# A change to a kernel

A Trainium2 kernel in Tile. Each change is traced through the code before it is run; then its result is given, and at the end why.

## The inputs

From the reference program:

~~~python
kernel_name = 'mk_xattn_ffn_d4_seqx_r4_756ab0'
~~~

The reference program's inputs, by name, type and shape:

~~~text
x: float32 [16, 256, 256]
ctx_2048: float32 [16, 256, 512]
itok_Bx1_68_817: int32 [16, 1]
mask_BxS2_if0: int32 [16, 256]
mask_BxS2_ik0: int32 [16, 256]
mask_BxS2_fk1: float32 [16, 256]
L0_xattn_b: float32 [256]
L0_ffn_router_w: float32 [256, 8]
L0_ffn_w1: float32 [8, 256, 1024]
L0_ffn_w2: float32 [8, 1024, 256]
L0_ffn_bias: float32 [1, 1, 256]
L1_xattn_W_in: float32 [256, 256]
L1_xattn_b_in: float32 [256]
L1_xattn_g_res: float32 [256]
L1_xattn_g_init: float32 [512]
L1_ffn_gate_w: float32 [8, 256]
L1_ffn_w_gate: float32 [8, 256, 352]
L1_ffn_w_up: float32 [8, 256, 352]
L1_ffn_w_down: float32 [8, 352, 256]
L1_ffn_sw_gate: float32 [256, 352]
L1_ffn_sw_up: float32 [256, 352]
L1_ffn_sw_down: float32 [352, 256]
L1_ffn_shared_gate_w: float32 [1, 256]
L2_xattn_b: float32 [1]
L2_ffn_n1_w: float32 [256]
L2_ffn_n2_w: float32 [256]
L2_ffn_wq: float32 [256, 256]
L2_ffn_wk: float32 [256, 256]
L2_ffn_wv: float32 [256, 256]
L2_ffn_wo: float32 [256, 256]
L2_ffn_qn_w: float32 [16]
L2_ffn_kn_w: float32 [16]
L2_ffn_gate_w: float32 [4, 256]
L2_ffn_e0_up: float32 [512, 256]
L2_ffn_e0_down: float32 [256, 512]
L2_ffn_e1_w1: float32 [512, 256]
L2_ffn_e1_w2: float32 [512, 256]
L2_ffn_e1_down: float32 [256, 512]
L2_ffn_e2_l1: float32 [512, 256]
L2_ffn_e2_l2: float32 [512, 512]
L2_ffn_e2_l3: float32 [512, 512]
L2_ffn_e2_l4: float32 [256, 512]
L2_ffn_e3_down: float32 [256, 256]
L2_ffn_e3_up: float32 [512, 256]
L2_ffn_e3_out: float32 [256, 512]
L3_xattn_W_src: float32 [512, 512]
L3_xattn_b_src: float32 [512]
L3_xattn_W_tgt: float32 [256, 256]
L3_xattn_b_tgt: float32 [256]
L3_xattn_W_out: float32 [256, 512]
L3_xattn_b_out: float32 [256]
L3_ffn_weight: float32 [256, 256]
L3_ffn_bias: float32 [256]
~~~

## The kernel

This version passes the check below. Parts that the changes do not touch are left out, as marked.

~~~python
import math
from contextlib import ExitStack
import concourse.bass as bass
import concourse.tile as tile
from concourse import mybir, bass_isa
from concourse.masks import make_identity
from concourse._compat import with_exitstack
F32 = mybir.dt.float32
BF16 = mybir.dt.bfloat16
I32 = mybir.dt.int32
U32 = mybir.dt.uint32
AF = mybir.ActivationFunctionType
# ... lines 13 to 16 left out
P = 128
# ... lines 18 to 22 left out
BLK = 256
NBLK = (2 * B * S + 8 * (BLK - 1)) // BLK
MASKED = 2.0 ** 100
# ... lines 26 to 29 left out
def tile_kernel(ctx: ExitStack, tc: tile.TileContext, a, out):
    nc = tc.nc
    V, A, G, T = nc.vector, nc.scalar, nc.gpsimd, nc.tensor
# ... lines 33 to 51 left out
    ident_bf = ct([P, P], "ident_bf", BF16)
    V.tensor_copy(ident_bf, ident)
# ... lines 54 to 60 left out
    for c in range(2):
        for j in range(4):
            for k in range(3):
                G.affine_select(
                    selw[:, c, :], selw[:, c, :], [[0, P]], ALU.not_equal, 1.0,
                    base=-(32 * j + 2 * k + c), channel_multiplier=1,
# ... lines 67 to 71 left out
    G.iota(iota, [[1, 256]], base=0, channel_multiplier=0, allow_small_or_imprecise_dtypes=True)
    desc = ct([P, 8], "desc")
    G.iota(desc, [[-1, 8]], base=8, channel_multiplier=0, allow_small_or_imprecise_dtypes=True)
    def row_bc(ap, n, name, pool=const):
        t = pool.tile([P, n], F32, name=name, tag=name)
        dma(t, ap.unsqueeze(0).to_broadcast([P, n]))
# ... lines 78 to 86 left out
    REG = B * S
# ... lines 88 to 94 left out
    G.iota(steps1, [[BLK, B]], base=0, channel_multiplier=0, allow_small_or_imprecise_dtypes=True)
    before = ct([P, P], "before")
    V.memset(before, 1.0)
    G.affine_select(before, before, [[1, P]], ALU.is_gt, 0.0, base=0, channel_multiplier=-1)
# ... lines 99 to 104 left out
    vd3 = [keep.tile([P, 2, D], F32, name=f"vd3{b}") for b in range(B)]
    turn = [0]
    def evac(dst, src, scale=None, on=None):
        turn[0] ^= 1
        if turn[0] if on is None else on is V:
            if scale is None:
                V.tensor_copy(dst, src)
            else:
                V.tensor_scalar(dst, src, scale, None, ALU.mult)
        else:
            if scale is None:
                A.copy(dst, src)
            else:
                A.activation(dst, src, AF.Copy, scale=scale)
    def rsqrt(dst, src, mul, add, n):
        t = small(n, f"rsq{n}")
        G.tensor_scalar(t, src, mul, add, ALU.mult, ALU.add)
        G.tensor_tensor(dst, t, neghalf[:, :n], ALU.pow)
    def rsqrt_newton(y, x, u):
        V.tensor_scalar(y.bitcast(I32), x.bitcast(I32), 1, None, ALU.logical_shift_right)
        V.tensor_scalar(y.bitcast(I32), y.bitcast(I32), -1, 0x5F3759DF, ALU.mult, ALU.add)
        for _ in range(3):
            V.tensor_tensor(u, y, y, ALU.mult)
            V.scalar_tensor_tensor(u, u, -0.5, x, ALU.mult, ALU.mult)
            V.scalar_tensor_tensor(y, u, 1.5, y, ALU.add, ALU.mult)
    def ln_stats(b, premul=1.0):
        mv = sm.tile([P, 2, 2], F32, name="mv", tag="mv")
        for t in range(2):
            st = small(6, "bnst")
            V.bn_stats(st, xs[b][:, t, :])
            V.bn_aggr(mv[:, t, :], st)
        r = small(2, "lnr")
        rsqrt(r, mv[:, :, 1], premul, premul * 1e-5, 2)
        return mv, r
    def normed(dst, b, t, mv, r, split=None):
        src = xs[b][:, t, :]
        if split:
            src = src.rearrange("p (h d) -> p h d", d=split)
        V.tensor_scalar(dst, src, mv[:, t, 0:1], r[:, t : t + 1], ALU.subtract, ALU.mult)
    def rms_of_normed(mv, r, eps):
        q = small(2, "rmsq")
        G.tensor_tensor(q, r, r, ALU.mult)
        G.tensor_tensor(q, q, mv[:, :, 1], ALU.mult)
        rr = small(2, "rmsr")
        rsqrt(rr, q, 1.0, eps, 2)
        return rr
    def transposed(dst, src, scale=None, on=None):
        p = ptr().rearrange("p (c t) -> p c t", c=2)
        for c in range(2):
            for t in range(2):
                T.transpose(p[:, c, t * P : (t + 1) * P], src[:, t, c * P : (c + 1) * P], ident)
        if scale is None:
            evac(dst, p, on=on)
        else:
            for c in range(2):
                evac(dst[:, c, :], p[:, c, :], scale[:, c : c + 1], on=on)
    at = [None]
    ring = [None]
    def rings(pool, bufs):
        def tile_():
            return pool.tile([P, 512], F32, name="big", tag="big", bufs=bufs)
        return tile_
    def score_max(cp, t, QT, KT, n, put, mask=None, causal=False):
        nk = P * (t + 1) if causal else S
        sc = [pmm().rearrange("p (i k) -> p i k", i=2) for j in range(4)]
        if mask is not None:
            for j in range(4):
                mask(sc[j], j, t)
        for i in range(2):
            c = 2 * cp + i
            for j in range(4):
                rows = slice(32 * j, 32 * j + n)
                T.matmul(
                    sc[j][:, i, :nk], lhsT=QT[rows, c, t * P : (t + 1) * P], rhs=KT[rows, c, :nk],
                    start=(mask is None), stop=True, skip_group_check=(mask is not None),
                )
        for j in range(4):
            put(j, sc[j][:, :, :nk])
    def probs(cp, kc, QT, KT, n, bias, scale, minus=None, mask=None, causal=False):
        q0 = kc * P if causal else 0
# ... lines 185 to 191 stand in the diff
                for j in range(4):
                    rows = slice(32 * j, 32 * j + 32)
                    T.matmul(sc[j][:, i, :], lhsT=sel[rows, i, :], rhs=minus[rows, :], start=True, stop=False)
            for j in range(4):
                rows = slice(32 * j, 32 * j + n)
                T.matmul(
                    sc[j][:, i, :], lhsT=KT[rows, c, kc * P : (kc + 1) * P], rhs=QT[rows, c, q0:],
                    start=(minus is None and mask is None), stop=True, skip_group_check=(mask is not None),
                )
        pT = []
        for j in range(4):
            e = ring[0]().rearrange("p (i q) -> p i q", i=2)
            A.activation(e[:, :, q0:], sc[j], AF.Exp, bias=bias, scale=scale)
            pT.append(e)
        return pT
    def weighted(O, cp, kc, pT, lhsT, causal=False):
        q0 = kc * P if causal else 0
        for i in range(2):
            for j in range(4):
                T.matmul(
                    O[32 * j : 32 * j + 32, i, q0:], lhsT=lhsT(kc, 8 * cp + 4 * i + j), rhs=pT[j][:, i, q0:],
                    start=(kc == 0 and i == 0), stop=(kc == 1), skip_group_check=True, tile_position=(0, 32 * j),
                )
    def heads_transposed(dst, src, h0, on=None, scale=None):
        p = ptr().rearrange("p (c q) -> p c q", c=4)
        for c in range(4):
            T.transpose(p[:, c, :], src[:, h0 + 4 * c : h0 + 4 * c + 4, :].rearrange("p h d -> p (h d)"), ident)
        evac(dst, p, scale, on=on)
    def normalized(t, O, dst):
        rec = small(16, "rec16")
        V.reciprocal(rec, O[:, :, 16])
        V.tensor_tensor(dst, O[:, :, :16], rec.unsqueeze(2).to_broadcast([P, 16, 16]), ALU.mult)
    nmp = []
    for i in range(2):
        m = ct([P, 2, 4, 32], f"nmp{i}", BF16)
        V.memset(m, 0.0)
        nmp.append(m)
    class Heads32:
        def __init__(self, b, QT, KT, val, maskrow, bias, scale, less, uT):
            self.b, self.QT, self.KT, self.val, self.maskrow = b, QT, KT, val, maskrow
            self.bias, self.scale, self.less, self.uT = bias, scale, less, uT
            self.m = sm.tile([P, 2, 4, 2], F32, name="max32", tag="max32")
            self.pT, self.sum = {}, {}
        def maxima(self, t):
            def mask(sc, j, t):
                one = slice(32 * j, 32 * j + 1)
                T.matmul(
                    sc, lhsT=ones_bf[one, :], rhs=self.maskrow[one, :].unsqueeze(1).to_broadcast([1, 2, S]),
                    start=True, stop=False, skip_group_check=True, tile_position=(32 * j, 0),
                )
            def put(j, sc):
                V.tensor_reduce(self.m[:, t, j, :], sc, AX.X, ALU.max, negate=True)
            score_max(0, t, self.QT, self.KT, 32, put, mask)
        def split(self):
            nm = nmp[self.b % 2]
            m = self.m
            if self.less is not None:
                V.tensor_scalar(m, m, self.less, None, ALU.subtract)
            rest = sm.tile([P, 2, 4, 2], F32, name="rest32", tag="rest32")
            V.tensor_copy(nm[:, :, :, 0:2], m)
            V.tensor_tensor(rest, m, nm[:, :, :, 0:2], ALU.subtract)
            V.tensor_copy(nm[:, :, :, 2:4], rest)
            V.tensor_tensor(nm[:, :, :, 4:6], rest, nm[:, :, :, 2:4], ALU.subtract)
        def turned(self):
            nm = nmp[self.b % 2]
            p = ptr()
            for t in range(2):
                T.matmul(
                    p[:, t * P : (t + 1) * P], lhsT=nm[:, t].rearrange("p j c -> p (j c)"), rhs=ident_bf,
                    start=True, stop=True,
                )
            self.minus = at[0].tile([P, S], BF16, name="minus", tag="minus")
            A.copy(self.minus, p[:, :S])
        def exps(self, kc):
            self.pT[kc] = probs(0, kc, self.QT, self.KT, 32, self.bias(kc), self.scale, self.minus)
        def added(self, j):
            r = self.sum[j] = ring[0]().rearrange("p (i q) -> p i q", i=2)
            G.tensor_tensor(r, self.pT[0][j], self.pT[1][j], ALU.add)
        def values(self, i):
            p = pacc().rearrange("p (k q) -> p k q", k=2)
            for k in range(2):
                for kc in range(1 if k and self.sum else 2):
                    for j in range(4):
                        h = 4 * i + j
                        T.matmul(
# ... lines 277 to 279 left out
                            start=(kc == 0 and k == 0), stop=(kc == 1 or bool(k and self.sum)), skip_group_check=True,
                            tile_position=(0, 32 * j),
# ... lines 282 to 285 left out
        def sums(self):
            p = ptr()[:, :S]
            for i in range(2):
                for kc in range(2):
                    for j in range(4):
                        T.matmul(
                            p[32 * j : 32 * j + 32, :], lhsT=onesel[:, i, :], rhs=self.pT[kc][j][:, i, :],
                            start=(i == 0 and kc == 0), stop=(i == 1 and kc == 1), skip_group_check=True, tile_position=(0, 32 * j),
# ... lines 294 to 296 left out
        def weighed(self, i):
            if i == 0:
                self.p = pacc().rearrange("p (i q) -> p i q", i=2)
            for kc in range(2):
                for j in range(4):
                    h = 4 * i + j
                    T.matmul(
                        self.p[32 * j : 32 * j + 32, i, :], lhsT=self.val[:, kc, 32 * h : 32 * h + 32], rhs=self.pT[kc][j][:, i, :],
                        start=(kc == 0 and i == 0), stop=(kc == 1), skip_group_check=True, tile_position=(0, 32 * j),
# ... lines 306 to 313 left out
    def softmax(dst, lg, n, E):
        m = small(n, f"smm{n}", bufs=2)
        V.tensor_reduce(m, lg, AX.X, ALU.max)
        V.tensor_tensor(dst, lg, m.unsqueeze(2).to_broadcast([P, n, E]), ALU.subtract)
        A.activation(dst, dst, AF.Exp)
        V.tensor_reduce(m, dst, AX.X, ALU.add)
        V.reciprocal(m, m)
        V.tensor_tensor(dst, dst, m.unsqueeze(2).to_broadcast([P, n, E]), ALU.mult)
    def top2(pr, n, E, ohs, ms):
        cand = sm.tile([P, n, E], F32, name=f"cand{n}", tag=f"cand{n}", bufs=2)
        cm = small(n, f"cm{n}", bufs=2)
        dbc = desc[:, 8 - E :].unsqueeze(1).to_broadcast([P, n, E])
        for k in range(2):
            V.tensor_reduce(ms[k], pr, AX.X, ALU.max)
            V.tensor_tensor(cand, pr, ms[k].unsqueeze(2).to_broadcast([P, n, E]), ALU.is_equal)
            V.tensor_tensor(cand, cand, dbc, ALU.mult)
            V.tensor_reduce(cm, cand, AX.X, ALU.max)
            V.tensor_tensor(ohs[k], cand, cm.unsqueeze(2).to_broadcast([P, n, E]), ALU.is_equal)
# ... lines 332 to 343 left out
    with ExitStack() as l01:
# ... lines 345 to 365 left out
        with ExitStack() as l0:
# ... lines 367 to 372 left out
            dma(bk, a["L0_b"].unsqueeze(0).to_broadcast([B, S]))
# ... lines 374 to 378 left out
            V.tensor_scalar(bias, iota[:B], lens, -1.0e12, ALU.is_ge, ALU.mult)
# ... lines 380 to 385 left out
            G.iota(eoff, [[CAP, 8]], base=0, channel_multiplier=0, allow_small_or_imprecise_dtypes=True)
# ... lines 387 to 406 left out
            def load(b):
# ... lines 408 to 410 left out
                for j in range(4):
# ... lines 412 to 415 left out
                    dma(KT[32 * j + 16 : 32 * j + 17, :, :], biasd[b : b + 1, :].unsqueeze(1).to_broadcast([1, 4, S]))
# ... lines 417 to 424 left out
                if 6 <= b < 6 + (NBLK * BLK + 1023) // 1024:
                    rows = xslots[(b - 6) * 1024 : min((b - 5) * 1024, NBLK * BLK), :]
                    dma(rows.rearrange("(p r) d -> p (r d)", p=P), zero[:, : rows.shape[0] * 2])
# ... lines 428 to 443 left out
            def maxima(b, u):
                t, cp = u // 2, u % 2
                def put(j, sc):
                    V.tensor_reduce(qps[b][t][:, 8 * cp + j : 8 * cp + j + 5 : 4, 17], sc, AX.X, ALU.max, negate=True)
# ... lines 448 to 497 left out
            def slots(b):
# ... lines 499 to 518 left out
                V.tensor_scalar(late, slot, float(CAP), float(16 * CAP), ALU.is_ge, ALU.mult)
                V.tensor_tensor(oh4, oh4, eoff.unsqueeze(1).to_broadcast([P, 2 * n, 8]), ALU.mult)
# ... lines 521 to 568 left out
        G.iota(iop, [[P, 2]], base=0, channel_multiplier=1, allow_small_or_imprecise_dtypes=True)
# ... lines 570 to 573 left out
        for c in range(2):
            G.affine_select(tri[:, c, :], tri[:, c, :], [[1, S]], ALU.is_ge, 0.0, base=-P * c, channel_multiplier=-1)
            for k in range(14):
                G.affine_select(
                    decay[:, c, :], decay[:, c, :], [[1, S]], ALU.not_equal,
                    math.exp(-SSM_EPS) * (-math.expm1(-SSM_EPS)) ** k, base=-P * c - k, channel_multiplier=-1,
# ... lines 580 to 583 left out
        def cumulated(dst, src):
            for lc in range(2):
# ... lines 586 to 588 left out
                V.tensor_scalar(dst[:, lc, :], p[:, :B], -1.0, None, ALU.add)
# ... lines 590 to 631 left out
        def patch_scan(b):
# ... lines 633 to 638 left out
            V.tensor_tensor(dep, p, b_in.unsqueeze(1).to_broadcast([P, 2, D]), ALU.add)
            p = ptr()
            for lc in range(2):
                T.transpose(p[:, lc * P : (lc + 1) * P], plug[:, lc, b : b + 1].to_broadcast([P, P]), ident)
# ... lines 643 to 688 left out
        with ExitStack() as l1:
# ... lines 690 to 726 left out
            def depool(b):
                dep, take, hT = deps.pop(b), takes.pop(b), hT1.pop(b)
                p = pmm().rearrange("p (t d) -> p t d", t=2)
                for t in range(2):
                    tok = slice(t * P, (t + 1) * P)
# ... lines 732 to 854 left out
            V.tensor_tensor(
                big, total.unsqueeze(2).to_broadcast([P, 8, B]),
                steps1.unsqueeze(1).to_broadcast([P, 8, B]), ALU.is_gt,
# ... lines 858 to 870 left out
            V.tensor_tensor(earlier, earlier, first.unsqueeze(1).to_broadcast([P, NT, 8]), ALU.add)
# ... lines 872 to 878 left out
            V.tensor_tensor(
                past, upto[i][:1].unsqueeze(1).to_broadcast([1, NBLK, 8]),
                iota[:1, :NBLK].unsqueeze(2).to_broadcast([1, NBLK, 8]), ALU.is_le,
# ... lines 882 to 915 left out
                transposed(x, xi1.pop(n), on=A)
                xi1[n] = x
            def block_up(n):
                x, (wg, wu, _) = xi1.pop(n), W[n]
                pg, pu, p2 = (pmm().rearrange("p (i t) -> p i t", i=2) for _ in range(3))
                for p, w in ((pg, wg), (pu, wu)):
                    for i in range(2):
                        for c in range(2):
                            T.matmul(p[:, i, :], lhsT=w[:, c, i * P : (i + 1) * P], rhs=x[:, c, :], start=(c == 0), stop=(c == 1))
                for i, w in enumerate((wg, wu)):
                    for c in range(2):
                        T.matmul(p2[:96, i, :], lhsT=w[:, c, 256:352], rhs=x[:, c, :], start=(c == 0), stop=(c == 1))
                h = h1s[n] = w1p.tile([P, 3, BLK], F32, name="hb", tag="hb")
                sl = w1p.tile([P, 3, BLK], F32, name="slb", tag="slb", bufs=1)
                A.activation(sl[:, :2, :], pg, AF.Silu)
                A.activation(sl[:96, 2, :], p2[:96, 0, :], AF.Silu)
                V.tensor_tensor(h[:, :2, :], sl[:, :2, :], pu, ALU.mult)
                V.tensor_tensor(h[:96, 2, :], sl[:96, 2, :], p2[:96, 1, :], ALU.mult)
            def block_down(n):
                h, wd = h1s.pop(n), W.pop(n)[2]
                p = pacc().rearrange("p (t d) -> p t d", t=2)
                for t in range(2):
                    for k in range(3):
                        m = P if k < 2 else 96
                        T.matmul(p[:, t, :], lhsT=h[:m, k, t * P : (t + 1) * P], rhs=wd[:m, k, :], start=(k == 0), stop=(k == 2))
                y = w1p.tile([P, 2, D], F32, name="yb", tag="yb")
                V.tensor_copy(y, p)
                dma(yslots[n * BLK : (n + 1) * BLK, :].rearrange("(s p) d -> p s d", p=P), y)
            for n in range(2):
                fetch(n)
            block_in(0)
            for n in range(NBLK + 1):
                if n + 2 < NBLK:
                    fetch(n + 2)
                if n + 1 < NBLK:
                    block_in(n + 1)
                if n < NBLK:
                    block_up(n)
                if n:
                    block_down(n - 1)
    M = 64
    def weight(pool, name, k, n0, n1, tag=None, bufs=None):
        k = k // P
        t = pool.tile([P, k, n1 - n0], F32, name=name, tag=tag or name, bufs=bufs)
        dma(t, a[name][:, n0:n1].rearrange("(c p) n -> p c n", p=P))
        return t
    with ExitStack() as l2:
        c2 = l2.enter_context(tc.tile_pool(name="c2", bufs=1))
        def t2(shape, name, dt=F32):
            return c2.tile(shape, dt, name=name, tag=name)
        lg = t2([P, NT, 4], "lg2")
        n2w = col(a["n2_w"], 2, "n2w", c2)
        reg2 = t2([P, 4], "reg2")
        G.iota(reg2, [[REG, 4]], base=0, channel_multiplier=0, allow_small_or_imprecise_dtypes=True)
        taken = [t2([P, 4], "taken")]
        V.memset(taken[0], 0.0)
        with ExitStack() as l2a:
            ca = l2a.enter_context(tc.tile_pool(name="ca", bufs=1))
            wp = at[0] = l2a.enter_context(tc.tile_pool(name="at2", bufs=2))
            ring[0] = rings(at[0], 12)
            psums(l2a, "ps2", 4, 1, 1)
            pf2 = l2a.enter_context(tc.tile_pool(name="ps2_ffn", bufs=2, space=PSUM))
            fp = l2a.enter_context(tc.tile_pool(name="fp2", bufs=8))
            l2a.enter_context(tc.manual_schedule(engines=BUSY))
            def ta(shape, name, dt=F32):
                return ca.tile(shape, dt, name=name, tag=name)
            b0 = ta([P, 1], "b0")
            dma(b0, a["L2_b"].unsqueeze(0).to_broadcast([P, 1]))
            n1w = col(a["n1_w"], 2, "n1w", ca)
            gw2 = weight(ca, "L2_gate_wT", D, 0, 4)
            wqk = ta([P, 2, 512], "wqk")
            for i, n in enumerate(("wqT", "wkT")):
                dma(wqk[:, :, i * D : (i + 1) * D], a[n].rearrange("(c p) n -> p c n", p=P))
            wv = weight(ca, "wvT", D, 0, D)
            wo = weight(ca, "woT", D, M, D)
            hw = ta([P, 2], "hw")
            V.memset(hw[:, 0:1], 4.0)
            V.memset(hw[:, 1:2], 1.0)
            for j in range(4):
                with nc.allow_non_contiguous_dma(reason="a vector of parameters"):
# ... lines 996 to 1009 stand in the diff
                V.memset(q, 0.0)
                qpads.append(q)
                k = ta([P, 16, 32], f"kpad2{i}")
                V.memset(k, 0.0)
                V.memset(k[:, :, 16], 1.0)
                kpads.append(k)
                v = ta([P, 2, 16, 32], f"vpad2{i}")
                G.memset(v, 1.0)
                vpads.append(v)
            kmi = ta([NT, P], "kmi", I32)
            dma(kmi, a["kmask"].rearrange("b (t p) -> (b t) p", p=P))
            kmf = ta([NT, P], "kmf")
            V.tensor_scalar(kmf, kmi, -1.0, 1.0, ALU.mult, ALU.add)
            p = ptr()
            T.transpose(p[:, :NT], kmf, ident[:NT, :NT])
            b_key = col(a["b_src"][:D], 2, "b_key", ca)
            b_val = row_bc(a["b_src"][D:], D, "b_val", ca)
            mrow = ta([NT, P], "mrow")
            dma(mrow, a["fmask"].rearrange("b (t p) -> (b t) p", p=P))
            T.transpose(p[:, NT : 2 * NT], mrow, ident[:NT, :NT])
            mcol = ta([P, NT], "mcol")
            V.tensor_copy(mcol, p[:, NT : 2 * NT])
            kcol = ta([P, NT], "kcol")
            V.tensor_scalar(kcol, p[:, :NT], -MASKED, b0, ALU.mult, ALU.add)
            X, hhs, hTs, xns, KTs, QTs, QMs, oTs, aos, aoTs, Os, pTs, stats, xfs = ({} for _ in range(14))
            norms = ta([P, 6 * B], "norms")
            ys, mvs, sqs, qks, rqs, xcs = {}, {}, {}, {}, {}, {}
            def x_load(b):
                ys[b] = []
                xs[b] = wp.tile([P, 2, D], F32, name="x2", tag="x2", bufs=5)
                dma(xs[b], xd1[b])
                val = load_v(b, wp)
                KT = wp.tile([P, 2, S], F32, name="KTx", tag="KTx")
                dma(KT, a["ctxT"][b, :D, :].rearrange("(c p) k -> p c k", p=P))
                mi = wp.tile([P, S], I32, name="mi", tag="mi", bufs=1)
                dma(mi, a["kmask"][b].unsqueeze(0).to_broadcast([P, S]))
                mb = wp.tile([P, S], BF16, name="mb", tag="mb")
                QT = wp.tile([P, 2, S], F32, name="QTx", tag="QTx", bufs=1)
                uT = wp.tile([P, 2, S], F32, name="uT", tag="uT", bufs=1)
                X[b] = Heads32(b, QT, KT, val, mb, lambda kc: kcol[:, 2 * b + kc : 2 * b + kc + 1], 1.0, b0, uT)
                X[b].mi = mi
            def x_fetch(b, t, k):
                y = wp.tile([P, D], F32, name="y", tag="y", bufs=4)
                G.indirect_dma_start(
                    out=y, out_offset=None, in_=yslots,
                    in_offset=bass.IndirectOffsetOnAxis(ap=idx1[:, k, 2 * b + t : 2 * b + t + 1], axis=0),
                )
                ys[b].append((t, k, y))
            def x_sum(b):
                for t, k, y in ys.pop(b):
                    i = 2 * b + t
                    V.scalar_tensor_tensor(xs[b][:, t, :], y, wk1[:, k, i : i + 1], xs[b][:, t, :], ALU.mult, ALU.add)
                mvs[b] = ln_stats(b, 32.0)
            def x_mask(b):
                G.tensor_scalar(X[b].maskrow, X[b].mi, 1.0, MASKED, ALU.subtract, ALU.mult)
            def x_norm(b):
                xns[b] = wp.tile([P, 2, D], F32, name="xn", tag="xn")
                for t in range(2):
                    normed(xns[b][:, t, :], b, t, *mvs[b])
            def x_queries(b):
                transposed(X[b].QT, xns.pop(b), on=A)
            def x_back(b):
                p = ptr().rearrange("p (t d) -> p t d", t=2)
                for t in range(2):
                    for c in range(2):
                        T.transpose(p[:, t, c * P : (c + 1) * P], X[b].uT[:, c, t * P : (t + 1) * P], ident)
                V.tensor_tensor(xs[b], xs[b], p, ALU.add)
                del X[b]
            def statistics(b):
                mv, r = ln_stats(b)
                rr = rms_of_normed(mv, r, 1.1920929e-07)
                s2 = small(2, "s2")
                G.tensor_tensor(s2, r, rr, ALU.mult)
                stats[b] = (norms[:, 6 * b : 6 * b + 4].rearrange("p (t k) -> p t k", k=2), norms[:, 6 * b + 4 : 6 * b + 6])
                G.tensor_copy(stats[b][0], mv)
                G.tensor_copy(stats[b][1], r)
                mvs[b] = mv, s2
            def norm(b):
                hhs[b] = wp.tile([P, 2, D], F32, name="hh", tag="hh")
                for t in range(2):
                    normed(hhs[b][:, t, :], b, t, *mvs[b])
                hTs[b] = wp.tile([P, 2, S], F32, name="hT", tag="hT", bufs=1)
                KTs[b] = wp.tile([P, 4, S], F32, name="KT", tag="KT")
                QTs[b] = wp.tile([P, 4, S], F32, name="QT", tag="QT", bufs=1)
                QMs[b] = wp.tile([P, 4, S], F32, name="QM", tag="QM", bufs=1)
                oTs[b] = wp.tile([P, 4, S], F32, name="oT", tag="oT", bufs=1)
            def turned(b):
                transposed(hTs[b], hhs.pop(b), n1w, A)
            def project(b, t):
                tok = slice(t * P, (t + 1) * P)
                va = vpads[b % 2]
                p = pmm()
                for c in range(2):
                    T.matmul(p, lhsT=hTs[b][:, c, tok], rhs=wqk[:, c, :], start=(c == 0), stop=(c == 1))
                pv = pmm()
                for c in range(2):
                    T.matmul(pv[:, :D], lhsT=hTs[b][:, c, tok], rhs=wv[:, c, :], start=(c == 0), stop=(c == 1))
                A.copy(va[:, t, :, :16], pv[:, :D].rearrange("p (h d) -> p h d", d=16))
                sq = wp.tile([P, 32, 16], F32, name="sq", tag="sq", bufs=1)
                qk = wp.tile([P, 32, 16], F32, name="qk", tag="qk")
                ph = p.rearrange("p (h d) -> p h d", d=16)
                A.activation(sq, ph, AF.Square)
                A.copy(qk, ph)
                sqs[t], qks[t] = sq, qk
            def head_squares(b, t):
                if t == 0:
                    rqs[b] = [sm.tile([P, 2, 32], F32, name=f"rq{i}", tag=f"rq{i}", bufs=2) for i in range(3)]
                V.tensor_reduce(rqs[b][0][:, t, :], sqs[t], AX.X, ALU.add)
            def head_scale(b):
                ss, rq, u = (r.rearrange("p t h -> p (t h)") for r in rqs[b])
                V.tensor_scalar(ss, ss, 1.0 / 16.0, 1.1920929e-07, ALU.mult, ALU.add)
                rsqrt_newton(rq, ss, u)
                for t in range(2):
                    for k, to in ((0, qpads[t]), (1, kpads[t])):
                        V.tensor_tensor(
                            to[:, :, :16], qks[t][:, 16 * k : 16 * k + 16, :],
                            rqs[b][1][:, t, 16 * k : 16 * k + 16].unsqueeze(2).to_broadcast([P, 16, 16]), ALU.mult,
                        )
                    G.memset(qpads[t][:, :, 16], 0.0)
                del rqs[b]
            def heads_q(b, t, to):
# ... lines 1131 to 1143 stand in the diff
                def put(j, sc):
                    V.tensor_reduce(qp[:, 8 * cp + j : 8 * cp + j + 5 : 4, 16], sc, AX.X, ALU.max, negate=True)
                score_max(cp, t, QTs[b], KTs[b], 32, put, mask, True)
            def exps(b, u):
                pTs[b, u] = probs(u // 2, u % 2, QMs[b], KTs[b], 32, 0.0, 1.0, None, maskT, True)
            def values(b, u):
                cp, kc = u // 2, u % 2
                if kc == 0:
                    Os[b] = pacc().rearrange("p (i q) -> p i q", i=2)
                weighted(Os[b], cp, kc, pTs.pop((b, u)), lambda k, h: vpads[b % 2][:, k, h, :], True)
                if kc == 1:
                    evac(oTs[b][:, 2 * cp : 2 * cp + 2, :], Os[b], on=A)
            def back(b, t):
                if t == 0:
                    aos[b] = wp.tile([P, 2, D], F32, name="ao", tag="ao", bufs=1)
                p = ptr()
                for c in range(4):
                    T.transpose(p[:, c * P : (c + 1) * P], oTs[b][:, c, t * P : (t + 1) * P], ident)
                normalized(t, p.rearrange("p (h d) -> p h d", d=32), aos[b][:, t, :].rearrange("p (h d) -> p h d", d=16))
            def back_turned(b):
                aoTs[b] = wp.tile([P, 2, S], F32, name="aoT", tag="aoT", bufs=1)
                transposed(aoTs[b], aos.pop(b), on=A)
            def out_project(b):
                xn, ss = xcs.pop(b), small(2, "ss")
                hh = hhs[b, 1] = wp.tile([P, 2, D], F32, name="h2", tag="h2", bufs=2)
                p = pmm().rearrange("p (t d) -> p t d", t=2)
                for t in range(2):
                    for c in range(2):
                        T.matmul(
                            p[:, t, : D - M], lhsT=aoTs[b][:, c, t * P : (t + 1) * P], rhs=wo[:, c, :],
                            start=(c == 0), stop=(c == 1),
                        )
                V.tensor_tensor(xn[:, :, M:], xn[:, :, M:], p[:, :, : D - M], ALU.add)
                for t in range(2):
                    A.activation(hh[:, t, :], xn[:, t, :], AF.Square, accum_out=ss[:, t : t + 1])
                r2 = small(2, "r2")
                rsqrt(r2, ss, 1.0 / D, 1.1920929e-07, 2)
                for t in range(2):
                    G.tensor_scalar(hh[:, t, :], xn[:, t, :], r2[:, t : t + 1], None, ALU.mult)
                for t in range(2):
                    G.tensor_tensor(xs[b][:, t, :], xs[b][:, t, :], xn[:, t, :], ALU.add)
            def normed_again(b):
                mv, r = stats.pop(b)
                xn = xcs[b] = wp.tile([P, 2, D], F32, name="xc", tag="xc")
                for t in range(2):
                    G.tensor_scalar(xn[:, t, :], xs[b][:, t, :], mv[:, t, 0:1], r[:, t : t + 1], ALU.subtract, ALU.mult)
            def experts_in(b):
                xfs[b] = wp.tile([P, 2, S], F32, name="xf", tag="xf", bufs=1)
                transposed(xfs[b], hhs[b, 1], n2w, A)
            def gates(b):
                p, xf = ptr(), xfs.pop(b)
                for t in range(2):
                    for c in range(2):
                        T.matmul(
                            p[:, 4 * t : 4 * t + 4], lhsT=xf[:, c, t * P : (t + 1) * P], rhs=gw2[:, c, :],
                            start=(c == 0), stop=(c == 1),
                        )
                V.tensor_scalar(
                    lg[:, 2 * b : 2 * b + 2, :], p[:, :8].rearrange("p (t e) -> p t e", t=2), FMAX, -FMAX, ALU.min, ALU.max
                )
            routes = {}
            def route(b):
                l, m = lg[:, 2 * b : 2 * b + 2, :], small(2, "rm")
                pr = routes[b] = sm.tile([P, 2, 4], F32, name="pr2", tag="pr2", bufs=2)
                V.tensor_reduce(m, l, AX.X, ALU.max)
                V.tensor_tensor(pr, l, m.unsqueeze(2).to_broadcast([P, 2, 4]), ALU.subtract)
                A.activation(pr, pr, AF.Exp)
            ohs = {}
            def routed(b):
                pr, m = routes.pop(b), small(2, "rm")
                V.tensor_reduce(m, pr, AX.X, ALU.add)
                V.reciprocal(m, m)
                V.tensor_tensor(pr, pr, m.unsqueeze(2).to_broadcast([P, 2, 4]), ALU.mult)
                oh = ohs[b] = sm.tile([P, 2, 2, 4], F32, name="ohx", tag="ohx", bufs=2)
                w = [wk2[:, k, 2 * b : 2 * b + 2] for k in range(2)]
                top2(pr, 2, 4, [oh[:, :, k, :] for k in range(2)], w)
                V.scalar_tensor_tensor(m, w[0], 1e-8, w[1], ALU.add, ALU.add)
                V.reciprocal(m, m)
                for k in range(2):
                    V.tensor_tensor(w[k], w[k], m, ALU.mult)
            def places(b):
# ... lines 1225 to 1236 left out
                V.tensor_tensor(pos, pos, reg2.unsqueeze(1).to_broadcast([P, 4, 4]), ALU.add)
# ... lines 1238 to 1242 left out
            scattered, apart = [], ta([P, 1], "apart")
# ... lines 1244 to 1278 left out
            def c_in(g, q):
# ... lines 1280 to 1291 left out
                dma(mrb, a["fmask"][b].unsqueeze(0).to_broadcast([P, S]))
# ... lines 1293 to 1309 left out
            def c_vals(g, q, t):
# ... lines 1311 to 1320 left out
                if t == 1:
                    v = fp.tile([P, 2, S], F32, name="hf", tag="hf")
                    V.tensor_tensor(v, p, b_val.unsqueeze(1).to_broadcast([P, 2, D]), ALU.add)
# ... lines 1324 to 1328 left out
            def f_rows(b, e):
                rows = slice(e * REG + b // 2 * S, e * REG + (b // 2 + 1) * S)
                return rows
# ... lines 1332 to 1447 left out
        with ExitStack() as l2e:
# ... lines 1449 to 1459 left out
            def tokens(e, n0, n):
                r, rows = n // P, slice(e * REG + n0, e * REG + n0 + n)
                xi = fx.tile([P, 4, D], F32, name="xi2", tag="xi2", bufs=3)
                dma(xi[:, :r, :], xe2[rows, :].rearrange("(p r) d -> p r d", r=r))
# ... lines 1464 to 1501 left out
                dma(ye2[rows, :].rearrange("(p r) d -> p r d", r=r), yo[:, :r, :])
# ... lines 1503 to 1510 left out
    with ExitStack() as l3:
# ... lines 1512 to 1532 left out
        for i in range(2):
            for j in range(4):
                G.memset(headsel[32 * j : 32 * j + 2, i, 32 * j : 32 * j + 32], 1.0)
            G.affine_select(
                headsel[:, i, :].rearrange("p (j c) -> p j c", c=32), headsel[:, i, :].rearrange("p (j c) -> p j c", c=32),
                [[-32, 4], [0, 32]], ALU.is_equal, 0.0, base=-i, channel_multiplier=1,
# ... lines 1539 to 1542 left out
        def fp8(dst, src, scale, n):
# ... lines 1544 to 1549 left out
            V.tensor_tensor(dst, y, m, ALU.subtract)
        def amax_scale(name, mx):
            am, p = t3([P, 1], f"am_{name}"), ptr()
            T.transpose(p[:, :P], mx.to_broadcast([P, P]), ident)
            V.tensor_reduce(am, p[:, :P], AX.X, ALU.max)
            V.tensor_scalar(am, am, 1e-12, None, ALU.max)
            sc = t3([P, 1], f"sc_{name}")
            V.reciprocal(sc, am)
            V.tensor_scalar(sc, sc, 448.0, None, ALU.mult)
            inv = t3([P, 1], f"inv_{name}")
            V.reciprocal(inv, sc)
            return sc, inv
# ... lines 1562 to 1564 left out
        V.tensor_reduce(wmax, wf, AX.XY, ALU.max, apply_absolute_value=True)
# ... lines 1566 to 1569 left out
        def prepare(b):
            dma(xs[b], xd2[b])
            mrb = mrbs[b] = wp.tile([P, S], F32, name="mrb", tag="mrb", bufs=3)
            dma(mrb, a["fmask"][b].unsqueeze(0).to_broadcast([P, S]))
# ... lines 1574 to 1594 left out
        def mask_row(b):
            G.tensor_scalar(X[b].maskrow, mrbs[b], 0.0, -MASKED, ALU.is_equal, ALU.mult)
        def statistics(b):
            stats[b] = ln_stats(b)
        def to_norm(dst, b):
            (mv, r), m = stats[b], small(2, "ss")
            V.scalar_tensor_tensor(m, mv[:, :, 0], -1.0, r, ALU.mult, ALU.mult)
            for t in range(2):
                A.activation(dst[:, t, :], xs[b][:, t, :], AF.Identity, bias=m[:, t : t + 1], scale=r[:, t : t + 1])
# ... lines 1604 to 1617 left out
        def finish(b, t):
# ... lines 1619 to 1621 left out
            tok = slice(t * P, (t + 1) * P)
# ... lines 1623 to 1648 left out
        with ExitStack() as l3a:
# ... lines 1650 to 1652 left out
            V.tensor_scalar(bcol, p[:, :NT], 0.0, -MASKED, ALU.is_equal, ALU.mult)
# ... lines 1654 to 1666 left out
        for b in range(B):
# ... lines 1668 to 1671 left out
            for c in range(2):
                for t in range(2):
                    T.matmul(p[:, c, t * P : (t + 1) * P], lhsT=zq[:, t, c * P : (c + 1) * P], rhs=ident_bf, start=True, stop=True)
# ... lines 1675 to 1717 left out
~~~

## The check

Each version is built for the chip and then run in the instruction-level simulator with its race detector on. The run must end, and the outputs must be finite and agree with the reference within bounds. A version can fail by a data race, a semaphore race, a deadlock, NaN or inf, wrong values, a read of memory that it has not written, or a refusal by the build. The simulator fills memory that was never written with NaN and refuses most reads of bytes that still belong to an earlier tile. Tile gives a tile its slot at its first write; tiles of one tag take their slots in the order in which the code first writes them, while other ready work may be reordered; a deadlock over slots is found when the kernel is built.

## Change 1, to the kernel above

~~~diff
--- before.py
+++ after.py
@@ -185,7 +185,7 @@
         sc = [pmm().rearrange("p (i q) -> p i q", i=2)[:, :, q0:] for j in range(4)]
         if mask is not None:
             for j in range(4):
-                mask(sc[j])
+                mask(sc[j], j)
         for i in range(2):
             c = 2 * cp + i
             if minus is not None:
@@ -996,14 +996,17 @@
                     dma(hw[32 * j : 32 * j + 16, 0:1], a["qn_w"].unsqueeze(1))
                     dma(hw[32 * j : 32 * j + 16, 1:2], a["kn_w"].unsqueeze(1))
             V.tensor_scalar(hw[:, 0:1], hw[:, 0:1], 0.25, None, ALU.mult)
-            trif = ta([P, 2, P], "trif")
-            V.memset(trif, 0.0)
-            G.affine_select(trif[:, 0, :], trif[:, 0, :], [[-1, P]], ALU.is_ge, -MASKED, base=0, channel_multiplier=1)
-            G.affine_select(trif[:, 1, :], trif[:, 1, :], [[1, P]], ALU.is_ge, -MASKED, base=0, channel_multiplier=-1)
-            tri2 = ta([P, 2, 2, P], "tri2", BF16)
-            for k in range(2):
-                for i in range(2):
-                    V.tensor_copy(tri2[:, k, i, :], trif[:, k, :])
+            tri2 = ta([P, 2, 4, P], "tri2", BF16)
+            V.memset(tri2, 0.0)
+            for j in range(4):
+                rows = tri2[32 * j : 32 * j + 32]
+                for s in range(4):
+                    G.affine_select(
+                        rows[:, 0, s, :], rows[:, 0, s, :], [[-1, P]], ALU.is_ge, -MASKED, base=32 * s, channel_multiplier=1
+                    )
+                    G.affine_select(
+                        rows[:, 1, s, :], rows[:, 1, s, :], [[1, P]], ALU.is_ge, -MASKED, base=-32 * s, channel_multiplier=-1
+                    )
             qpads, kpads, vpads = [], [], []
             for i in range(2):
                 q = ta([P, 16, 32], f"qpad2{i}")
@@ -1131,13 +1134,18 @@
                 heads_transposed(to[b][:, :, t * P : (t + 1) * P], qpads[t], 0, A, hw[:, 0:1])
             def heads_k(b, t):
                 heads_transposed(KTs[b][:, :, t * P : (t + 1) * P], kpads[t], 0, A, hw[:, 1:2])
+            def strips(dst, j, k):
+                rows = slice(32 * j, 32 * j + 32)
+                for s in range(4):
+                    T.matmul(
+                        dst[32 * s : 32 * s + 32], lhsT=ident_bf[rows, rows],
+                        rhs=tri2[rows, k, s].unsqueeze(1).to_broadcast([32, 2, P]),
+                        start=True, stop=False, skip_group_check=True, tile_position=(32 * j, 32 * s),
+                    )
             def mask(sc, j, t):
-                T.matmul(
-                    sc[:, :, t * P : (t + 1) * P], lhsT=ident_bf, rhs=tri2[:, 0],
-                    start=True, stop=False, skip_group_check=True,
-                )
-            def maskT(sc):
-                T.matmul(sc[:, :, :P], lhsT=ident_bf, rhs=tri2[:, 1], start=True, stop=False, skip_group_check=True)
+                strips(sc[:, :, t * P : (t + 1) * P], j, 0)
+            def maskT(sc, j):
+                strips(sc[:, :, :P], j, 1)
             def maxima(b, u):
                 t, cp = u // 2, u % 2
                 qp = qpads[t]
~~~

### Trace

1. The hunks in order.
   - Hunk 1: in `probs`, `mask(sc[j])` becomes `mask(sc[j], j)`.
   - Hunk 2: `trif` (F32) and the `[P, 2, 2, P]` `tri2` give way to a BF16 `tri2` of `[P, 2, 4, P]`, zeroed by VectorE and filled by 32 GpSimd `affine_select` calls on 32-partition slices.
   - Hunk 3: a helper `strips` issues four 32x32 matmuls per call into the four quadrants of one `pmm` bank. `mask` and `maskT` call it with `j`.

2. Call signatures. `score_max` calls `mask(sc[j], j, t)`, and the new `mask(sc, j, t)` matches. `probs` now calls `mask(sc[j], j)`, and `maskT(sc, j)` matches. `Heads32.exps` passes no mask to `probs`. Its own `mask(sc, j, t)` goes only through `score_max`. Layer-0 calls of `probs` are left out, so nothing is concluded about them.

3. Space. Old bytes per partition: `trif` 2*128*4 = 1024, `tri2` 2*2*128*2 = 1024, total 2048. New `tri2`: 2*4*128*2 = 2048. No growth.

4. What does `tri2` hold?
   - `rows = tri2[32*j : 32*j+32]` and `rows[:, 0, s, :]` is `[32, 128]`. With the channel index r counted from the start of the operand, the k=0 test is 32s + r - q >= 0. It keeps 0 there and otherwise writes -MASKED.
   - Example j=0, s=0: r - q. Middle, j=2, s=1: 32 + r - q, for partition 64 + r. Last, j=3, s=3: 96 + r - q.
   - The old plane was p - q >= 0 for output row p = 32s + r, so the values agree and do not depend on j.
   - For k=1 the test is q - 32s - r >= 0, against the old q - p >= 0. This agrees as well.
   - Could the index be the absolute partition? Then j=1 would be off by 32. The printed full-tile uses start at partition 0 and cannot tell the two apart, and the Trainium skill does not say. An index over the operand's own channels is the natural reading of an instruction on a slice. This stays a small risk.
   - -2^100 is exact in BF16.

5. Order of the writers. `V.memset(tri2, 0.0)` precedes the GpSimd calls, and Tile puts a wait across those engines. Each `affine_select` reads and writes the same `[32, 128]` bytes, so no core reads what another core wrote. The matmuls on TensorE wait on GpSimd through Tile. The removed `V.tensor_copy` took with it only the GpSimd-to-VectorE wait for `trif`, which has no remaining printed reader. Is there a cycle under `manual_schedule`? The memset stands before the selects, and the selects before the matmuls, so all edges point forward.

6. One call by hand, `strips(dst, j, 0)` with j=2.
   - `lhsT=ident_bf[64:96, 64:96]` is a 32x32 identity, so the product is `rhs` unchanged.
   - `rhs=tri2[64:96, 0, s]` is `[32, 128]`, then `[32, 1, 128]`, broadcast to `[32, 2, 128]`: 256 moving columns.
   - The output `dst[32*s : 32*s+32]` is `[32, 2, 128]`, equal in shape.
   - `tile_position=(64, 32*s)` matches the SBUF start 64 and the PSUM start 32s. For j=s=3 it is (96, 96), with 32 rows and 32 columns, within the array.
   - Both operands are BF16 and the output is fp32 PSUM. All are legal for TensorE.
   - Zero times -2^100 is a signed zero, so no NaN arises.

7. Does `start=True` for s=1 undo the bits of s=0? The Trainium skill's PSUM page states that the first matmul of a group clears the 2 KiB bank only over the 32-partition quadrants written. Four strips write four distinct quadrants. The printed `sums` also opens groups at `p[32*j : 32*j + 32, :]` for j=0..3 and then accumulates in each, which needs the same rule.

8. Bits and the score matmuls.
   - `score_max`, t=1: nk=256, and the strips set columns 128:256 of each i and clear the rest. The score matmul has `start=False` and writes `sc[j][:, i, :256]`: columns 0:128 are overwritten, and 128:256 are added to the mask.
   - t=0: nk=128 and the mask covers 0:128, so all is added. The reduction reads only `:nk`.
   - `probs`, kc=0: q0=0, the mask is at 0:128, and 128:256 is clear and overwritten. kc=1: q0=128, `sc[j]` is `[P, 2, 128]`, and all of it is masked and added.
   - The Exp reads exactly the written columns. No unwritten PSUM is read.

9. Row tiles and banks. Two TensorE writes into one bank from different row tiles may collide. Bank `sc[j]` gets its strips from row group j. Its score matmuls use `rows = slice(32*j, 32*j + n)` with n=32, the same row group. Different j use different `pmm` tiles, each [P, 512] fp32 and so one bank. The strips at s=0..3 are different column tiles in one row tile, which may share a bank. Does the score matmul land after the strips? The skill's TensorE page says matmuls start and complete in program order, so the add lands after the mask.

10. Reuse of a `pmm` bank. The next tile in a slot waits for the VectorE or ScalarE reader of the former one, so strips of another row group do not meet old writes. The tile count per call stays at four out of the four `pmm` slots, so slot order is unchanged.

11. Names. In the setup, `rows`, `s`, `j` are plain loop names. `strips`, `c_in` and others take their own locals, and `S` is a different name. `q` and `k` are rebound in the following loop as before. A left-out use of `trif` or the old `tri2` shape cannot be seen.

12. Weighing. Mask values and bits agree with the former behaviour, shapes and tile positions match their operands, and the new form keeps each bank within one row tile. The riskiest new access is the set of four starts in one bank followed by a 128-row accumulation. It is closed by quadrant-wise clearing together with `dst[32 * s : 32 * s + 32]`. The remaining doubt is the channel index of `affine_select` on a slice. The forecast is that the version passes.

Verdict before the run: it passes the check (chance of passing: 87 in 100).

### Result

The version passed the check. It also gave the right result on a Trainium2 chip.

## Why change 1 passed

A near version was refused by the build:

~~~text
ValueError: Not enough space for pool "fp2" with 52 kb per partition, max_allocated=0 in MemoryType.SB. There was 46.03125 kb per partition left
  Pool allocated at kernel.py:978
  line 1725, in kernel: tile_kernel(tc, args, res)
~~~

From that version to this one:

~~~diff
--- before.py
+++ after.py
@@ -997,8 +997,8 @@
                     dma(hw[32 * j : 32 * j + 16, 1:2], a["kn_w"].unsqueeze(1))
             V.tensor_scalar(hw[:, 0:1], hw[:, 0:1], 0.25, None, ALU.mult)
-            trif = ta([P, 2, 4, P], "trif")
-            V.memset(trif, 0.0)
+            tri2 = ta([P, 2, 4, P], "tri2", BF16)
+            V.memset(tri2, 0.0)
             for j in range(4):
-                rows = trif[32 * j : 32 * j + 32]
+                rows = tri2[32 * j : 32 * j + 32]
                 for s in range(4):
                     G.affine_select(
@@ -1008,7 +1008,4 @@
                         rows[:, 1, s, :], rows[:, 1, s, :], [[1, P]], ALU.is_ge, -MASKED, base=-32 * s, channel_multiplier=-1
                     )
-            tri2 = ta([P, 2, 4, 2, P], "tri2", BF16)
-            for i in range(2):
-                V.tensor_copy(tri2[:, :, :, i, :], trif)
             qpads, kpads, vpads = [], [], []
             for i in range(2):
@@ -1142,5 +1139,6 @@
                 for s in range(4):
                     T.matmul(
-                        dst[32 * s : 32 * s + 32], lhsT=ident_bf[rows, rows], rhs=tri2[rows, k, s],
+                        dst[32 * s : 32 * s + 32], lhsT=ident_bf[rows, rows],
+                        rhs=tri2[rows, k, s].unsqueeze(1).to_broadcast([32, 2, P]),
                         start=True, stop=False, skip_group_check=True, tile_position=(32 * j, 32 * s),
                     )
~~~

The easiest break is SBUF space in `l2a`. The near version held an F32 `trif` of `[P, 2, 4, P]`, 2·4·128·4 = 4096 bytes per partition, and a BF16 `tri2` of `[P, 2, 4, 2, P]`, another 4096: 8192 in all. The build had 46.03125 kb left for `fp2`, which needs 52, so it was 5.96875 kb short.

This version writes the mask straight into `tri2 = ta([P, 2, 4, P], "tri2", BF16)`, 2048 bytes, equal to the total before the change. That frees 6144 bytes, exactly 6 kb, leaving about 52.03125: a margin of 32 bytes, by this arithmetic. The second copy for `i` is replaced by `.unsqueeze(1).to_broadcast([32, 2, P])` on the matmul's `rhs`. The deciding rule, that a pool must fit in what is left, comes from the message.

The PSUM side holds because the four starts lie in different 32-partition quadrants, `dst[32 * s : 32 * s + 32]`. The PSUM page says `first_mm` clears only the quadrants written. Strips and scores of one `sc[j]` also stay in row group j, so two row tiles do not write one bank at once.

The trace in hindsight. The forecast was right. Steps 3, 7, 8 and 9 decided it; step 3's 2048 against 2048 bytes recounts correctly, though it did not show how little room was left.

Step 5 is false in "took with it only the GpSimd-to-VectorE wait": TensorE's wait on VectorE's copy into `tri2` went too, replaced by its wait on the GpSimd selects.

Step 4 rested on a guess about the channel index of `affine_select` on a slice; the passing check and the chip result settle that it counts from the operand's first partition. Step 10's four `pmm` slots rest on the left-out `psums`. Left-out uses of `trif`, open in step 11, caused no failure.

To carry over. When a mask or constant tile is widened in a nearly full SBUF scope, add up the bytes of the tile and of any staging copy in its pool, and see whether a broadcast operand replaces a stored copy. When one matmul start becomes several in a bank and later matmuls still add to what each wrote, check that each writes its own 32-partition quadrants; check also that different row tiles do not write one bank and quadrant at once.
